# A change to a kernel

A Trainium2 kernel in Tile. Each change is traced through the code before it is run; then its result is given, and at the end why.

## The inputs

From the reference program:

~~~python
kernel_name = 'mk_gnn_ffn_d1_gnn_r8_61fc6c'
~~~

The reference program's inputs, by name, type and shape:

~~~text
x: float32 [384, 1024]
src: int32 [12288]
dst: int32 [12288]
edge_type_5: int32 [12288]
L0_gnn_edge_type_weights: float32 [4]
L0_gnn_wq: float32 [1024, 1024]
L0_gnn_bq: float32 [1024]
L0_gnn_wk: float32 [1024, 1024]
L0_gnn_bk: float32 [1024]
L0_gnn_wv: float32 [1024, 1024]
L0_gnn_bv: float32 [1024]
L0_gnn_wiq: float32 [1024, 1024]
L0_gnn_biq: float32 [1024]
L0_gnn_wik: float32 [1024, 1024]
L0_gnn_bik: float32 [1024]
L0_gnn_wiv: float32 [1024, 1024]
L0_gnn_biv: float32 [1024]
L0_gnn_wo: float32 [1024, 1024]
L0_gnn_bo: float32 [1024]
L0_ffn_w1_w: float32 [512, 1024]
L0_ffn_w1_s: float32 [512]
L0_ffn_w2_w: float32 [512, 1024]
L0_ffn_w2_s: float32 [512]
L0_ffn_h1_w: float32 [512, 512]
L0_ffn_h1_s: float32 [512]
L0_ffn_h2_w: float32 [512, 512]
L0_ffn_h2_s: float32 [512]
L0_ffn_w3_w: float32 [1024, 512]
L0_ffn_w3_s: float32 [1024]
~~~

## The kernel

This version passes the check below. Parts that the changes do not touch are left out, as marked.

~~~python
# ... lines 1 to 4 stand in the diff
from concourse.masks import make_identity
from concourse._compat import with_exitstack
FP = mybir.dt.float32
FR = mybir.dt.float32r
BF = mybir.dt.bfloat16
HF = mybir.dt.float16
I32 = mybir.dt.int32
U16 = mybir.dt.uint16
AF = mybir.ActivationFunctionType
ALU = mybir.AluOpType
N = 384
F = 1024
FH = 512
E = 12288
H = 16
D = 64
P = 128
NT = N // P
KF = F // P
KH = FH // P
NCOL = E // P
# ... lines 26 to 33 stand in the diff
FAR = 1e30
BQ, BK, BV, BIQ, BIK, W1S, W2S, H1S, H2S = 0, 8, 16, 24, 32, 40, 44, 48, 52
NVEC = 56
@with_exitstack
def gnn_ffn_kernel(ctx: ExitStack, tc: tile.TileContext, x, edges, etw, vecs, rows,
                   wq, wiq, wk, wik, wv, wiv, wo, w1, w2, h1, h2, w3, out):
    nc = tc.nc
    const = ctx.enter_context(tc.tile_pool(name="const", bufs=1))
    wpool = ctx.enter_context(tc.tile_pool(name="weights", bufs=4))
    act = ctx.enter_context(tc.tile_pool(name="act", bufs=1))
    stage = ctx.enter_context(tc.tile_pool(name="stage", bufs=2))
    small = ctx.enter_context(tc.tile_pool(name="small", bufs=4))
    ps_mm = ctx.enter_context(tc.tile_pool(name="ps_mm", bufs=2, space=bass.MemoryType.PSUM))
    engines = mybir.EngineType
    order = ctx.enter_context(ExitStack())
    order.enter_context(tc.manual_schedule(
        engines={engines.SP, engines.Activation, engines.DVE, engines.PE}))
    xs = act.tile([P, NT, F], FP, name="xs")
    for queue, c in ((nc.sync, slice(0, FH)), (nc.scalar, slice(FH, F))):
        queue.dma_start(xs[:, 0, c], x[:P, c])
    for t in (1, 2):
        nc.sync.dma_start(xs[:, t, :], x[t * P:(t + 1) * P, :])
    ed = const.tile([P, 3, NCOL], I32, name="ed")
    nc.scalar.dma_start(ed, edges)
    wt = const.tile([P, 4], FP, name="wt")
    vec = const.tile([P, NVEC], FP, name="vec")
    row = const.tile([P, 2, F], FP, name="row")
    def load_small():
        nc.sync.dma_start(vec, vecs)
        nc.sync.dma_start(wt, bass.AP(tensor=etw.tensor, offset=etw.offset, ap=[[0, P], [1, 4]]))
    biv = const.tile([P, KF], FP, name="biv")
    def load_rows():
        nc.sync.dma_start(row, bass.AP(tensor=rows.tensor, offset=rows.offset + F,
                                       ap=[[0, P], [F, 2], [1, F]]))
# ... lines 68 to 80 stand in the diff
                    v[:, :, a:b], src[:, c0 + a:c0 + b].rearrange("(k p) n -> p k n", p=P)))
                if a == 0 and between:
                    between()
            views.append(v)
            at += k * n
        return views
    ident = const.tile([P, P], FP, name="ident")
    make_identity(nc, ident)
    eps = const.tile([P, 1], FP, name="eps")
# ... lines 90 to 98 stand in the diff
        if st is None:
            st = small.tile([P, 2, 6], FP, name="st")
            for i in range(2):
                statistics(t, st, i)
        mv = small.tile([P, 2], FP, name="mv")
        nc.vector.bn_aggr(mv, st.rearrange("p a b -> p (a b)"))
        sd = small.tile([P, 1], FP, name="sd")
        nc.scalar.activation(sd, mv[:, 1:2], AF.Sqrt, bias=eps, scale=1.0)
        rs = small.tile([P, 1], FP, name="rs")
        nc.vector.reciprocal(rs, sd)
        mr = small.tile([P, 1], FP, name="mr")
        nc.vector.scalar_tensor_tensor(mr, mv[:, 0:1], -1.0, rs, op0=ALU.mult, op1=ALU.mult)
        return mv, rs, mr
    def layernorm(t, xn, st=None):
        mv, rs, mr = moments(t, st)
        nc.vector.tensor_scalar(xn[:, :FH], xs[:, t, :FH], mv[:, 0:1], rs,
                                op0=ALU.subtract, op1=ALU.mult)
        nc.scalar.activation(xn[:, FH:], xs[:, t, FH:], AF.Identity, bias=mr, scale=rs)
    def matmul_T(w, src, o):
        nk = w.shape[1]
        ps = ps_mm.tile([P, 512], FP, tag="mm", name="ps")
        for k in range(nk):
            nc.tensor.matmul(ps[:, :N], lhsT=w[:, k, o * P:(o + 1) * P], rhs=src[:, k, :],
                             start=(k == 0), stop=(k == nk - 1))
        return ps[:, :N]
    def matmul_R(w, src, t):
        nk = w.shape[1]
        ps = ps_mm.tile([P, 512], FP, tag="mm", name="ps")
        for k in range(nk):
            nc.tensor.matmul(ps[:, :w.shape[2]], lhsT=src[:, k, t * P:(t + 1) * P], rhs=w[:, k, :],
                             start=(k == 0), stop=(k == nk - 1))
        return ps[:, :w.shape[2]]
    halves = lambda name, w: [(f"{name}{i}", [(w, i * FH, (i + 1) * FH)]) for i in range(2)]
    plan = (halves("wq", wq) + halves("wiq", wiq) + halves("wv", wv) + halves("wiv", wiv)
            + halves("wk", wk) + halves("wik", wik) + halves("wo", wo))
    ffn = [("w1", [(w1, 0, FH)]), ("w2", [(w2, 0, FH)]),
           ("h12", [(h1, 0, FH), (h2, 0, FH)]), ("w3", [(w3, 0, F)])]
    early = []
# ... lines 137 to 143 stand in the diff
    lows = const.tile([P, len(pieces)], FP, name="lows")
    def inspect(raws):
        for raw in raws:
            at = lows.shape[1] - len(pieces)
            w, i = pieces.pop(0)
            nc.sync.dma_start(raw, bass.AP(tensor=w.tensor, offset=w.offset + i * P * F,
                                           ap=[[F, P], [1, F]]))
            low = raw.bitcast(U16).rearrange("p (f two) -> p f two", two=2)[:, :, 0]
            nc.scalar.activation(junk, low, AF.Copy, accum_out=lows[:, at:at + 1])
    q2T = act.tile([P, KF, N], FP, name="q2T")
    xT = act.tile([P, KF, N], FP, tag="xT", name="xT")
    with tc.tile_pool(name="edge", bufs=1) as ep, tc.tile_pool(name="krow", bufs=2) as krp, \
# ... lines 156 to 164 stand in the diff
        spare = ep.tile([P, CHUNK], FP, name="spare")
        nc.gpsimd.iota(spare, pattern=[[P, CHUNK]], base=CELLS, channel_multiplier=1,
                       allow_small_or_imprecise_dtypes=True)
        later = jp.bitcast(FP)
        bare = ep.tile([P, NT, N], FP, name="bare")
        edf = ep.tile([P, 2, NCOL], FP, name="edf")
        key = ep.tile([P, NCOL], FP, name="key")
        keyr = ep.tile([NCOL, P], FP, name="keyr")
        sp = ep.tile([P, 4, 4], FP, name="sp")
        sts = [small.tile([P, 2, 6], FP, name="st") for _ in range(NT)]
        mvs, sds, rss, mrs, xn = {}, {}, {}, {}, {}
        wide, narrow = slice(0, FH), slice(FH, F)
# ... lines 177 to 180 left out
        def deviation(t):
            mvs[t] = small.tile([P, 2], FP, name="mv")
            nc.vector.bn_aggr(mvs[t], sts[t].rearrange("p a b -> p (a b)"))
            sds[t] = small.tile([P, 1], FP, name="sd")
            nc.scalar.activation(sds[t], mvs[t][:, 1:2], AF.Sqrt, bias=eps, scale=1.0)
        def scales(t):
            rss[t] = small.tile([P, 1], FP, name="rs")
            nc.vector.reciprocal(rss[t], sds[t])
            mrs[t] = small.tile([P, 1], FP, name="mr")
            nc.vector.scalar_tensor_tensor(mrs[t], mvs[t][:, 0:1], -1.0, rss[t],
                                           op0=ALU.mult, op1=ALU.mult)
            xn[t] = stage.tile([P, F], FP, tag="stage", name="xn")
        def normal(t):
            nc.vector.tensor_scalar(xn[t][:, wide], xs[:, t, wide], mvs[t][:, 0:1], rss[t],
                                    op0=ALU.subtract, op1=ALU.mult)
            nc.scalar.activation(xn[t][:, narrow], xs[:, t, narrow], AF.Identity, bias=mrs[t],
                                 scale=rss[t])
        pts = {}
        def turned(t):
            for g in range(2):
                pts[t, g] = ps_up.tile([P, 4, P], FP, tag="up", name="pt")
                for i in range(4):
                    k = 4 * g + i
                    nc.tensor.transpose(pts[t, g][:, i, :], xn[t][:, k * P:(k + 1) * P], ident)
        def evicted(t, g, copy):
            copy(xT[:, 4 * g:4 * g + 4, t * P:(t + 1) * P], pts.pop((t, g)))
        with tc.tile_pool(name="ps_up", bufs=5, space=bass.MemoryType.PSUM) as ps_up:
# ... lines 208 to 218 left out
            evicted(0, 0, nc.scalar.copy)
# ... lines 220 to 222 left out
            evicted(0, 1, nc.scalar.copy)
# ... lines 224 to 229 left out
            evicted(1, 0, nc.scalar.copy)
            nc.vector.scalar_tensor_tensor(key, edf[:, 0, :], float(N), edf[:, 1, :],
                                           op0=ALU.mult, op1=ALU.add)
            turned(2)
            kt = ps_mm.tile([P, 512], FP, tag="mm", name="kt")
            nc.tensor.transpose(kt[:NCOL, :P], key, ident)
            evicted(1, 1, nc.scalar.copy)
            evicted(2, 0, nc.vector.tensor_copy)
            evicted(2, 1, nc.scalar.copy)
            nc.vector.tensor_copy(keyr, kt[:NCOL, :P])
            nc.sync.dma_start(keyd, keyr)
        nc.vector.scalar_tensor_tensor(sp[:, 0, :], wt, -1.0, wt, op0=ALU.mult, op1=ALU.max)
# ... lines 242 to 251 stand in the diff
        val = ep.tile([P, NCOL], FP, name="val")
        def values():
            ty = ep.tile([P, NCOL], I32, name="ty")
            nc.vector.tensor_scalar(ty, ed[:, 2, :], 3.0, None, op0=ALU.add)
            ty3 = ep.tile([P, NCOL], I32, name="ty3")
# ... lines 257 to 263 stand in the diff
        def keys(c0):
            n = min(CHUNK + DEEP - 1, NCOL - c0)
            kr = krp.tile([P, CHUNK + DEEP - 1, P], FP, tag="kr", name="kr")
            src = keyd[c0:c0 + n, :]
            nc.sync.dma_start(kr[:, :n, :], bass.AP(tensor=src.tensor, offset=src.offset,
                                                    ap=[[0, P], [P, n], [1, P]]))
            return kr.rearrange("p c j -> p (c j)")
        def flight(c):
            return DEEP if c // 16 in DENSE else DEEP - 1
        def targets(c0, krf):
            for j in range(CHUNK):
# ... lines 275 to 277 left out
                nc.vector.scalar_tensor_tensor(jk[:, :w], krf[:, j * P:j * P + w], key[:, c:c + 1],
                                               later[:, :w], op0=ALU.is_equal, op1=ALU.mult,
                                               accum_out=cnt[:, c:c + 1])
            s = slice(c0, c0 + CHUNK)
            lost = krp.tile([P, CHUNK], FP, tag="lost", name="lost")
            nc.vector.scalar_tensor_tensor(lost, cnt[:, s], 0.0, spare, op0=ALU.is_gt, op1=ALU.mult)
            nc.vector.tensor_tensor(cell[:, s], key[:, s], lost, op=ALU.max)
        sent = []
        def after(ins, earlier):
            tc.add_manual_dep(ins, earlier.name, mybir.DependencyInfo(
                mybir.DependencyClass.Sync, mybir.DependencyReason.DATA), reason="table")
        def scatter(c0):
            for c in range(c0, c0 + CHUNK):
                i = nc.gpsimd.indirect_dma_start(
                    out=tab, in_=val[:, c:c + 1], in_offset=None,
                    out_offset=bass.IndirectOffsetOnAxis(ap=cell[:, c:c + 1], axis=0)).ins
                for other in sent[max(c - flight(c) + 1, 0):]:
                    tc.declare_no_dep(i, other, reason="no cell in common")
# ... lines 296 to 302 stand in the diff
            c0 = next(asked, None)
            if c0 is not None:
                krs.append(keys(c0))
        def chunk(more=True):
            c0 = len(sent)
            targets(c0, krs.pop(0))
            if c0 == 0:
                values()
            scatter(c0)
            if more:
                ask()
        ask()
        ask()
        nc.sync.dma_start(cells, bare)
        def project(src, name, bias):
            dst = act.tile([P, KF, N], FP, tag="t", name=name, bufs=2)
            for half in range(2):
                (w,) = queue.pop(0)
                for i in range(4):
                    o = 4 * half + i
                    ps = matmul_T(w, src, i)
                    nc.scalar.activation(dst[:, o, :], ps, AF.Identity, bias=bias[:, o:o + 1])
                prefetch()
            return dst
        def minus(to, a, b):
            nc.vector.tensor_tensor(to, a, b, op=ALU.subtract)
        def quarters(src, n):
            return [src[:, k:k + HK, r:r + n] for r in (0, n) for k in (0, HK)]
        def row_sums(src, n, **place):
            sums = act.tile([P, 4, HK, n], FP, name="sums", **place)
            s1, s2, s3, s4 = (sums[:, i] for i in range(4))
            a11, a12, a21, a22 = quarters(src, n)
            minus(s3, a11, a21)
            nc.vector.tensor_add(s1, a21, a22)
            minus(s2, s1, a11)
            minus(s4, a12, s2)
            return s1, s2, s3, s4
        def blocks(at=0):
            left, right = queue[at][0], queue[at + 1][0]
# ... lines 342 to 353 stand in the diff
                for k in range(HK):
                    nc.tensor.matmul(ps[o // 2][:, o % 2, :HN], lhsT=w[:, k, o * P:(o + 1) * P],
# ... lines 356 to 362 stand in the diff
            c11, c12, c21, c22 = (dst[:, o:o + HK, r:r + HN] for r, o in
                                  ((0, 0), (0, HK), (HN, 0), (HN, HK)))
            def plus(to, ps, more):
                for p in range(2):
                    o = slice(2 * p, 2 * p + 2)
                    nc.vector.tensor_add(to[:, o, :], ps[p], more[:, o, :])
            def finish(to, ps, more, column):
                for o in range(4):
                    nc.vector.scalar_tensor_tensor(
                        to[:, o, :], ps[o // 2][:, o % 2, :], bias[:, column + o:column + o + 1],
                        more[:, o, :], op0=ALU.add, op1=ALU.add)
            m1 = product(b11, a11)
# ... lines 375 to 383 stand in the diff
            m2 = product(b21, a12)
            beside[2]()
            finish(c11, m2, c11, 0)
            minus(b21, b21, b11)
            m5 = product(b12, s1)
            plus(c12, m5, c12)
            finish(c22, m5, c21, HK)
            beside[3]()
            finish(c12, product(b22, s4), c12, HK)
            finish(c21, product(b21, a22), c21, 0)
            for _ in range(2):
                queue.pop(0)
                prefetch()
# ... lines 397 to 404 stand in the diff
            ask()
            chunk(False)
            prefetch()
            ask()
            sums_x = row_sums(xT, HN, tag="k2T")
# ... lines 410 to 425 stand in the diff
            def product_R(steps):
                ps = ps_st.tile([P, 512], FP, tag="st", name="ps")
                for i, (x, w) in enumerate(steps):
                    nc.tensor.matmul(ps, lhsT=x, rhs=w, start=i == 0, stop=i == len(steps) - 1)
                return ps
            def block(x, w):
                return product_R([(x[:, k, :], w[:, k, :]) for k in range(HK)])
            def last_tile(half):
# ... lines 434 to 449 stand in the diff
            add(c21, m7, c12)
            add(c11, m2, c11)
            minus(b21, b21, b11)
# ... lines 453 to 470 stand in the diff
    k2T = act.tile([P, KF, N], FP, tag="k2T", name="k2T")
    ps_ff = ctx.enter_context(tc.tile_pool(name="ps_ff", bufs=4, space=bass.MemoryType.PSUM))
    late = ctx.enter_context(tc.tile_pool(name="late", bufs=1))
# ... lines 474 to 484 stand in the diff
            inspect([raw[:, i, :] for i in range(NT)])
        inspect([stage.tile([P, F], FP, tag="stage", name="raw") for _ in range(n)])
    with tc.tile_pool(name="attn", bufs=1) as ap, \
            tc.tile_pool(name="ps_pt", bufs=2, space=bass.MemoryType.PSUM) as ps_pt:
# ... lines 489 to 506 stand in the diff
            for j in range(2):
                sc = bank("sc")
                r = slice(j * D, (j + 1) * D)
                nc.tensor.matmul(sc[:, :N], lhsT=q2T[r, pair, t * P:(t + 1) * P],
                                 rhs=k2T[r, pair, :], start=True, stop=True)
                out.append(sc)
            return out
        def exponentials(u, scs):
            t = u % NT
            es[u] = []
            dens[u] = small.tile([P, 2], FP, name="den")
# ... lines 518 to 524 stand in the diff
                es[u].append(e)
        def normalised(u):
            rd = small.tile([P, 2], FP, name="rd")
            nc.vector.reciprocal(rd, dens.pop(u))
            for j, e in enumerate(es[u]):
                nc.vector.tensor_scalar(e, e, rd[:, j:j + 1], None, op0=ALU.mult)
        def transposed(u):
            pair, t = divmod(u, NT)
            out = []
            for j, e in enumerate(es.pop(u)):
                pt = ps_pt.tile([P, NT, P], FP, tag="pt", name="pp")
                for m in range(NT):
                    nc.tensor.transpose(pt[:, m, :], e[:, m * P:(m + 1) * P], ident)
                out.append((pTs[pair % 2][:, j * NT:(j + 1) * NT, t * P:(t + 1) * P], pt))
            return out
        def weighted(pair):
            av = ps_mm.tile([P, 512], FP, tag="mm", name="av")
            for m in range(NT):
                for j in range(2):
                    h = 2 * pair + j
                    nc.tensor.matmul(av[j * D:(j + 1) * D, :N], lhsT=v2[:, m, h * D:(h + 1) * D],
                                     rhs=pTs[pair % 2][:, j * NT + m, :],
                                     start=(m == 0), stop=(m == NT - 1))
            nc.scalar.activation(aT[:, pair, :], av[:, :N], AF.Identity,
                                 bias=biv[:, pair:pair + 1])
        units = H // 2 * NT
# ... lines 551 to 561 stand in the diff
            for u, sc in zip(new, scs):
                exponentials(u, sc)
            if s >= 2 and max(slots[s - 2]) >= NT * pairs + NT - 1:
                weighted(pairs)
                pairs += 1
            for i in range(2):
                if i < len(old):
                    pt = transposed(old[i])
                    nc.vector.tensor_copy(*pt[0])
                    nc.scalar.copy(*pt[1])
# ... lines 572 to 600 stand in the diff
    def remainder(lo, full, hi):
        nc.vector.tensor_tensor(lo, full, hi.bitcast(FP), op=ALU.subtract)
    def transpose_x2(t):
        for g in range(2):
            pt = ps_out.tile([P, 4, P], FP, tag="out", name="pt")
            for i in range(4):
                k = 4 * g + i
                nc.tensor.transpose(pt[:, i, :], xn[:, t, k * P:(k + 1) * P], ident)
# ... lines 609 to 646 stand in the diff
            for n, (w, x, k) in enumerate(todo):
                nc.tensor.matmul(ps[:, rows], lhsT=w[:, k, o * P:(o + 1) * P], rhs=x[:, k, rows],
                                 start=n == 0, stop=n == len(todo) - 1)
        def products(w, src):
            return [(w, src[i], k) for i in parts for k in range(w.shape[1])]
        def accumulate(groups, nk):
            for k in range(nk):
                for ps, operands in groups:
                    for i in parts:
                        l, r = operands(i, k)
                        nc.tensor.matmul(ps, lhsT=l, rhs=r, start=(i, k) == (0, 0),
                                         stop=(i, k) == (len(parts) - 1, nk - 1))
        taken = []
        def bank():
            taken.append(len(taken) % 3)
            if taken[-1] == 2:
                return ps_mm.tile([P, 512], FP, tag="mm", name="ps")
            return ps_ff.tile([P, 512], FP, tag="ff", name="ps")
        if not fast:
            plan.extend(ffn)
            for _ in ffn:
                prefetch()
            (w1s,), (w2s,), h12, (w3s,) = [queue.pop(0) for _ in ffn]
            transpose_x2(NT - 1)
            x2T = [act.tile([P, KF, N], FP, tag="xT", name="x2T")]
            nc.vector.tensor_add(x2T[0], x2[0].bitcast(FP), x2[1].bitcast(FP))
        else:
            (w1s,), (w2s,) = early
            h12, (w3s,) = [load_w(*p, rounded=True) for p in ffn[2:]]
            x2T = x2
        def hidden():
            a = act.tile([P, KF, N], FR if fast else FP, tag="t", name="g", bufs=2)
            return [a[:, i * KH:(i + 1) * KH, :] for i in parts]
# ... lines 680 to 682 left out
        if fast:
            two, one = slice(0, 2 * P), slice(2 * P, N)
            for n, (o, w) in enumerate(order_ff[:3]):
                if n == 2:
                    transpose_x2(NT - 1)
                ahead[o, id(w)] = bank()
                mm_T(ahead[o, id(w)], products(w, x2T), o, two)
        for o in range(KH):
            ps = []
            for w in (w1s, w2s):
                p = ahead.get((o, id(w)))
                if p is None:
                    p = bank()
                    mm_T(p, products(w, x2T), o, slice(0, N))
# ... lines 697 to 705 stand in the diff
                nc.scalar.copy(g[0][:, o, :], full)
                remainder(g[1][:, o, :], full, g[0][:, o, :])
        loaded = small.tile([P, 1], FP, name="loaded")
        nc.scalar.activation(loaded, eps, AF.Gelu)
        for w, s in zip(h12, (H1S, H2S)):
            g2 = hidden()
            for some in (range(3), range(3, KH)):
                ps = [(bank()[:, :N], lambda i, k, o=o: (w[:, k, o * P:(o + 1) * P], g[i][:, k, :]))
# ... lines 714 to 720 stand in the diff
                        remainder(g2[1][:, o, :], full, g2[0][:, o, :])
            g = g2
        y = act.tile([P, NT, F], FP, tag="t", name="y", bufs=2)
        half = FH // 2
        ends = [(t, a, a + FH) for t in range(NT) for a in (0, FH)][:-1]
        ends += [(NT - 1, FH, FH + half), (NT - 1, FH + half, F)]
        for some in (ends[:3], *([e] for e in ends[3:])):
            ps = [(bank()[:, :b - a], lambda i, k, t=t, a=a, b=b: (
                g[i][:, k, t * P:(t + 1) * P], w3s[:, k, a:b])) for t, a, b in some]
            accumulate(ps, KH)
            for (t, a, b), (p, _) in zip(some, ps):
                nc.vector.tensor_mul(y[:, t, a:b], p, row[:, 1, a:b])
                nc.vector.tensor_add(y[:, t, a:b], y[:, t, a:b], xs[:, t, a:b])
                nc.sync.dma_start(out[t * P:(t + 1) * P, a:b], y[:, t, a:b])
    with tc.If(low_bits == 0, preferred_fallthrough_block=True) as exact:
# ... lines 736 to 739 left out
def kernel(**inputs):
    import numpy as np
    import concourse.bacc as bacc
    from concourse.bass_utils import run_bass_kernel_spmd
    a = {k: np.asarray(v) for k, v in inputs.items()}
# ... lines 745 to 748 left out
    ins = {
        "x": np.ascontiguousarray(a["x"]),
        "edges": np.ascontiguousarray(np.stack(
            [a[n].reshape(NCOL, P).T for n in ("src", "dst", "edge_type_5")], axis=1)),
        "etw": np.ascontiguousarray(g("edge_type_weights")),
        "vecs": np.ascontiguousarray(np.concatenate(
            [col(g(n)) for n in ("bq", "bk", "bv", "biq", "bik")]
            + [col(f(n)) for n in ("w1_s", "w2_s", "h1_s", "h2_s")], axis=1)),
        "rows": np.ascontiguousarray(np.stack([g("biv"), g("bo"), f("w3_s")])),
        **{n: T(g(n)) for n in ("wq", "wiq", "wk", "wik", "wv", "wiv", "wo")},
# ... lines 759 to 761 left out
    args = [nc.dram_tensor(f"in_{n}", v.shape, mybir.dt.from_np(v.dtype), kind="ExternalInput").ap()
            for n, v in ins.items()]
    out = nc.dram_tensor("out", (N, F), FP, kind="ExternalOutput").ap()
    with tile.TileContext(nc) as tc:
        gnn_ffn_kernel(tc, *args, out)
    r = run_bass_kernel_spmd(nc, [{f"in_{n}": v for n, v in ins.items()}], core_ids=[0])
    return r.results[0]["out"]
~~~

## The check

Each version is built for the chip and then run in the instruction-level simulator with its race detector on. The run must end, and the outputs must be finite and agree with the reference within bounds. A version can fail by a data race, a semaphore race, a deadlock, NaN or inf, wrong values, a read of memory that it has not written, or a refusal by the build. The simulator fills memory that was never written with NaN and refuses most reads of bytes that still belong to an earlier tile. Tile gives a tile its slot at its first write; tiles of one tag take their slots in the order in which the code first writes them, while other ready work may be reordered; a deadlock over slots is found when the kernel is built. The race detector takes semaphore waits and drains, with what follows from them, as order. Queue order serves between TensorE's matmuls and transposes, except in the row-tile case below; on another engine it does not order a compute instruction's write after an earlier compute instruction's read, whatever the distance. It also counts as data races, when nothing orders them, two engines on one PSUM bank and 32-partition quadrant, reads included; two matmuls from different row tiles of one tiling mode into one bank and quadrant; and two Pool instructions in which different Q7 cores both read or both write the same 16 partitions, the cores being counted from each operand's start partition. A wait on an engine's compute instruction covers its earlier compute instructions. Most reads of SBUF or PSUM bytes last written under another tensor's name are refused, padding included.

## Change 1, to the kernel above

~~~diff
--- before.py
+++ after.py
@@ -1,4 +1,5 @@
 from contextlib import ExitStack
+from itertools import chain
 import concourse.bass as bass
 import concourse.tile as tile
 from concourse import mybir
@@ -26,8 +27,7 @@
 HN = N // 2
 HK = KF // 2
 DEEP = 3
-DENSE = (0, 1, 2, 4)
-AHEAD = 3
+DENSE = (0, 1, 2, 4, 5)
 CHUNK = 8
 CELLS = N * N
 EPS = 1e-5
@@ -68,13 +68,13 @@
         with nc.allow_non_contiguous_dma(reason="a number per feature"):
             nc.sync.dma_start(biv, bass.AP(tensor=rows.tensor, offset=rows.offset,
                                            ap=[[1, P], [P, KF]]))
-    def load_w(name, parts, rounded=False, between=None):
+    def load_w(name, parts, rounded=False, late=False, between=None):
         w = wpool.tile([P, 8 * FH], FR if rounded else FP, tag="w", name=name)
         views, at = [], 0
         for src, c0, c1 in parts:
             k, n = src.shape[0] // P, c1 - c0
             v = w[:, at:at + k * n].rearrange("p (k n) -> p k n", k=k)
-            queue = nc.gpsimd if rounded else nc.sync
+            queue = nc.gpsimd if rounded or late else nc.sync
             cuts = (0, n // 2, n) if between else (0, n)
             for a, b in zip(cuts, cuts[1:]):
                 tc.keep_in_program_order(queue.dma_start(
@@ -90,9 +90,8 @@
     nc.vector.memset(eps, EPS)
     ones = const.tile([P, 1], FP, name="ones")
     nc.vector.memset(ones, 1.0)
-    negw = const.tile([P, 4], FP, name="negw")
-    biks = const.tile([P, KF], FP, name="biks")
-    nmask = const.tile([P, NT, N], FP, name="nmask")
+    w8 = const.tile([P, 4], FP, name="w8")
+    mask = const.tile([P, NT, N], FP, name="mask")
     def statistics(t, st, i):
         nc.vector.bn_stats(st[:, i, :], xs[:, t, i * FH:(i + 1) * FH])
     def moments(t, st=None):
@@ -137,7 +136,8 @@
     queue = []
     def prefetch(between=None):
         if plan:
-            queue.append(load_w(*plan.pop(0), between=between))
+            name, parts = plan.pop(0)
+            queue.append(load_w(name, parts, late=name[:2] == "wo", between=between))
     prefetch(load_small)
     pieces = [(w, i) for w in (w1, w2, h1, h2, w3)
               for i in range(w.shape[0] * w.shape[1] // (P * F))]
@@ -156,9 +156,9 @@
             tc.tile_pool(name="table", bufs=1, space=bass.MemoryType.DRAM) as dram:
         tab = dram.tile([CELLS + CHUNK * P, 1], FP, name="tab")
         keyd = dram.tile([NCOL, P], FP, name="keyd")
-        nc.gpsimd.memset(nmask, 0.0)
+        nc.gpsimd.memset(mask, 0.0)
         for t in range(NT):
-            nc.gpsimd.affine_select(nmask[:, t, :], nmask[:, t, :], pattern=[[1, N]], base=-t * P,
+            nc.gpsimd.affine_select(mask[:, t, :], mask[:, t, :], pattern=[[1, N]], base=-t * P,
                                     channel_multiplier=-1, compare_op=ALU.not_equal, fill=1.0)
         jp = ep.tile([P, DEEP * P], I32, name="jp")
         nc.gpsimd.iota(jp, pattern=[[1, DEEP * P]], base=0, channel_multiplier=-1)
@@ -242,10 +242,10 @@
         nc.scalar.activation(sp[:, 1, :], sp[:, 0, :], AF.Exp, scale=-1.0)
         nc.scalar.activation(sp[:, 2, :], sp[:, 1, :], AF.Ln, bias=1.0, scale=1.0)
         nc.vector.tensor_scalar(later, jp, 0.0, None, op0=ALU.is_gt)
-        nc.vector.tensor_scalar(bare, nmask, 0.0, FAR, op0=ALU.is_equal, op1=ALU.mult)
+        nc.vector.tensor_scalar(bare, mask, 0.0, -8.0 * FAR, op0=ALU.is_equal, op1=ALU.mult)
         nc.vector.scalar_tensor_tensor(sp[:, 3, :], wt, 0.0, sp[:, 2, :], op0=ALU.max, op1=ALU.add)
-        nc.vector.tensor_scalar(negw, sp[:, 3, :], -1.0, None, op0=ALU.mult)
-        nc.vector.scalar_tensor_tensor(bare, nmask, negw[:, 3:4], bare, op0=ALU.mult, op1=ALU.add)
+        nc.vector.tensor_scalar(w8, sp[:, 3, :], 8.0, None, op0=ALU.mult)
+        nc.vector.scalar_tensor_tensor(bare, mask, w8[:, 3:4], bare, op0=ALU.mult, op1=ALU.add)
         cells = tab[:CELLS, 0].rearrange("(t p m) -> p t m", t=NT, p=P)
         cnt = ep.tile([P, NCOL], FP, name="cnt")
         cell = ep.tile([P, NCOL], I32, name="cell")
@@ -257,7 +257,7 @@
             nc.vector.tensor_single_scalar(ty3, ty, 3, op=ALU.bitwise_and)
             for j in range(4):
                 vj = ep.tile([P, NCOL], FP, tag="vj", name="vj")
-                nc.vector.tensor_scalar(vj if j else val, ty3, float(j), negw[:, j:j + 1],
+                nc.vector.tensor_scalar(vj if j else val, ty3, float(j), w8[:, j:j + 1],
                                         op0=ALU.is_equal, op1=ALU.mult)
                 if j:
                     nc.vector.tensor_add(val, val, vj)
@@ -296,7 +296,6 @@
                 for other in sent[max(c - DEEP, 0):max(c - flight(c) + 1, 0)]:
                     after(i, other)
                 sent.append(i)
-        nc.vector.tensor_scalar(biks, vec[:, BIK:BIK + KF], -0.125, None, op0=ALU.mult)
         krs = []
         asked = iter(range(0, NCOL, CHUNK))
         def ask():
@@ -342,12 +341,13 @@
             return left[:, :HK, :], right[:, :HK, :], left[:, HK:, :], right[:, HK:, :]
         def third(at=0):
             b11, b12, b21, b22 = blocks(at)
-            t3 = tp.tile([P, HK, FH], FP, tag="t3", name="t3")
-            minus(t3, b22, b12)
-            return t3
-        def first():
-            b11, b12, b21, b22 = blocks()
-            minus(b12, b12, b11)
+            minus(b12, b22, b12)
+        def paired(w, g):
+            w = w.rearrange("p k (g h c) -> p k g h c", h=2, c=P)[:, :, g]
+            return [w[:, k:k + HK, :, h] for k in (0, HK) for h in (0, 1)]
+        def paired_third(w):
+            b11, b12, b21, b22 = paired(w, slice(0, 2))
+            minus(b12, b22, b12)
         def product(w, x):
             ps = [ps_st.tile([P, 2, 256], FP, tag="st", name="ps") for _ in range(2)]
             for o in range(4):
@@ -356,7 +356,7 @@
                                      rhs=x[:, k, :], start=(o % 2, k) == (0, 0),
                                      stop=(o % 2, k) == (1, HK - 1))
             return [p[:, :, :HN] for p in ps]
-        def project_fast(src, sums, t3, dst, bias, beside):
+        def project_fast(src, sums, dst, bias, beside):
             b11, b12, b21, b22 = blocks()
             s1, s2, s3, s4 = sums
             a11, a12, a21, a22 = quarters(src, HN)
@@ -375,9 +375,10 @@
             for p in range(2):
                 nc.scalar.copy(c11[:, 2 * p:2 * p + 2, :], m1[p])
             beside[0]()
-            m7 = product(t3, s3)
-            nc.vector.tensor_add(b11, b11, t3)
+            m7 = product(b12, s3)
+            nc.vector.tensor_add(b11, b11, b12)
             beside[1]()
+            minus(b12, b22, b11)
             m6 = product(b11, s2)
             plus(c12, m6, c11)
             plus(c21, m7, c12)
@@ -397,8 +398,7 @@
             return dst
         nothing = lambda: None
         inputs = [*range(HK, KF), *range(HK)]
-        with tc.tile_pool(name="third", bufs=1) as tp, \
-                tc.tile_pool(name="ps_st", bufs=6, space=bass.MemoryType.PSUM) as ps_st:
+        with tc.tile_pool(name="ps_st", bufs=6, space=bass.MemoryType.PSUM) as ps_st:
             prefetch()
             chunk(False)
             prefetch()
@@ -410,16 +410,13 @@
             chunk()
             load_rows()
             qT = project(xT, "qT", vec[:, BQ:])
-            t3 = third()
-            first()
+            third()
             chunk()
             sums_q = row_sums(qT, HN, tag="v2")
-            t3s = []
-            project_fast(qT, sums_q, t3, q2T, vec[:, BIQ:],
-                         [chunk, chunk, chunk, lambda: t3s.append(third(2))])
+            project_fast(qT, sums_q, q2T, vec[:, BIQ:],
+                         [nothing, lambda: (chunk(), chunk()), chunk, lambda: third(2)])
             vT = act.tile([P, KF, N], FP, tag="t", name="vT", bufs=2)
-            project_fast(xT, sums_x, t3s.pop(), vT, vec[:, BV:],
-                         [first, chunk, chunk, lambda: (t3s.append(third(2)), chunk())])
+            project_fast(xT, sums_x, vT, vec[:, BV:], [nothing, chunk, chunk, chunk])
             v2 = act.tile([P, NT, F], FP, tag="v2", name="v2")
             (a11, a12, a21, a22), (b11, b12, b21, b22) = quarters(vT, P), blocks()
             c11, c12, c21, c22 = (v2[:, t, c:c + FH] for t in (0, 1) for c in (0, FH))
@@ -434,16 +431,16 @@
                 return product_R([(vT[:, k, 2 * P:], queue[half][0][:, k, :]) for k in inputs])
             def add(to, ps, more):
                 nc.vector.tensor_add(to, ps, more)
-            t3 = t3s.pop()
             nc.scalar.copy(c11, block(a11, b11))
             s1, s2, s3, s4 = row_sums(vT, P, tag="t", bufs=2)
+            chunk()
+            nc.scalar.copy(v2[:, 2, FH:], last_tile(1))
+            third()
+            chunk()
             nc.scalar.copy(v2[:, 2, :FH], last_tile(0))
-            chunk()
-            nc.vector.tensor_add(b11, b11, t3)
-            nc.scalar.copy(v2[:, 2, FH:], last_tile(1))
-            chunk()
+            nc.vector.tensor_add(b11, b11, b12)
+            m7 = block(s3, b12)
             minus(b12, b22, b11)
-            m7 = block(s3, t3)
             m6 = block(s2, b11)
             m2 = block(a12, b21)
             add(c12, m6, c11)
@@ -453,18 +450,18 @@
             m5 = block(s1, b12)
             add(c12, m5, c12)
             add(c22, m5, c21)
-            t3 = third(2)
+            third(2)
             add(c12, block(s4, b22), c12)
             add(c21, block(a22, b21), c21)
             for _ in range(2):
                 queue.pop(0)
                 prefetch()
-            read = nc.gpsimd.dma_start(nmask, cells).ins
+            read = nc.gpsimd.dma_start(mask, cells).ins
             for i in sent[-DEEP:]:
                 after(read, i)
             biased = lambda t: lambda: nc.vector.tensor_add(xs[:, t, :], xs[:, t, :], row[:, 0, :])
             kT = act.tile([P, KF, N], FP, tag="t", name="kT", bufs=2)
-            project_fast(xT, sums_x, t3, kT, vec[:, BK:], [first, *(biased(t) for t in range(NT))])
+            project_fast(xT, sums_x, kT, vec[:, BK:], [biased(t) for t in range(NT)] + [lambda: paired_third(queue[2][0])])
     wik = [queue.pop(0)[0] for _ in range(2)]
     wos = [queue.pop(0)[0] for _ in range(2)]
     aT = act.tile([P, KF, N], FP, tag="xT", name="aT")
@@ -474,11 +471,15 @@
     junk = late.tile([P, F], BF, name="junk")
     def bank(name="ps"):
         return ps_ff.tile([P, 512], FP, tag="ff", name=name)
-    def out_steps(ps, t, half, k0, k1):
+    begun = {}
+    def out_steps(ps, t, half, k0, k1, end=KF, start=0):
         for k in range(k0, k1):
             nc.tensor.matmul(ps, lhsT=aT[:, k, t * P:(t + 1) * P], rhs=wos[half][:, k, :],
-                             start=k == 0, stop=k == KF - 1)
-        return k1
+                             start=k == start, stop=k == end - 1)
+    def begin(t, half, k0, k1):
+        ps, _, start = begun.get((t, half)) or (bank(), k0, k0)
+        out_steps(ps, t, half, k0, k1, start=start)
+        begun[t, half] = ps, k1, start
     def inspect_more(trio, n=0):
         if trio:
             raw = act.tile([P, NT, F], FP, tag="t", name="raw", bufs=2)
@@ -489,18 +490,51 @@
         pTs = [act.tile([P, KF, N], FP, tag="t", name="pTa", bufs=2),
                ap.tile([P, 2 * NT, N], FP, name="pTb")]
         es, dens = {}, {}
-        def project_k2():
-            for o in range(KF):
-                ps = ps_mm.tile([P, 512], FP, tag="mm", name="ps")
-                for k in inputs:
-                    nc.tensor.matmul(ps[:, :N], lhsT=wik[o // 4][:, k, o % 4 * P:(o % 4 + 1) * P],
-                                     rhs=kT[:, k, :], start=k == inputs[0], stop=k == inputs[-1])
-                    if k == inputs[-1]:
-                        nc.scalar.activation(k2T[:, o, :], ps[:, :N], AF.Identity,
-                                             bias=biks[:, o:o + 1], scale=-0.125)
-                        if o % 4 == 3:
-                            early.append(load_w(*ffn[o // 4], rounded=True))
-                    yield
+        s1, s2, s4 = (ap.tile([P, HK, HN], FP, name=f"s{i}") for i in (1, 2, 4))
+        a11, a12, a21, a22 = quarters(kT, HN)
+        def project_k2(half, g, lag):
+            b11, b12, b21, b22 = paired(wik[half], g)
+            c = k2T[:, 4 * half:4 * half + 4, :].rearrange("p (g h) n -> p g h n", h=2)[:, g]
+            c11, c12, c21, c22 = (c[:, :, h, r:r + HN] for r in (0, HN) for h in (0, 1))
+            n = g.stop - g.start
+            def copies(ps):
+                nc.scalar.copy(c11, ps)
+                nc.scalar.copy(c12, ps)
+                nc.vector.tensor_add(b11, b11, b12)
+            def finish(to, ps, more, h):
+                for i in range(n):
+                    o = BIK + 4 * half + 2 * (g.start + i) + h
+                    nc.vector.scalar_tensor_tensor(to[:, i, :], ps[:, i, :], vec[:, o:o + 1],
+                                                   more[:, i, :], op0=ALU.add, op1=ALU.add)
+            def m2(ps):
+                finish(c11, ps, c11, 0)
+                minus(b21, b21, b11)
+            def m7(ps):
+                nc.vector.tensor_add(c22, ps, c12)
+                minus(b12, b22, b11)
+            def m5(ps):
+                nc.vector.tensor_add(c12, ps, c12)
+                finish(c22, ps, c22, 1)
+            waiting = []
+            for w, x, use in ((b11, a11, copies), (b21, a12, m2),
+                              (b11, s2, lambda ps: nc.vector.tensor_add(c12, ps, c12)),
+                              (b12, a21, m7), (b21, a22, lambda ps: finish(c21, ps, c22, 0)),
+                              (b12, s1, m5), (b22, s4, lambda ps: finish(c12, ps, c12, 1))):
+                ps = ps_mm.tile([P, 2, 256], FP, tag="mm", name="ps")
+                for i in range(n):
+                    for k in range(HK):
+                        nc.tensor.matmul(ps[:, i, :HN], lhsT=w[:, k, i, :], rhs=x[:, k, :],
+                                         start=(i, k) == (0, 0), stop=(i, k) == (n - 1, HK - 1))
+                        if waiting and i * HK + k == lag - 1:
+                            waiting.pop()()
+                        yield
+                waiting.append(lambda ps=ps[:, :n, :HN], use=use: use(ps))
+                if lag == 0:
+                    waiting.pop()()
+            for left in waiting:
+                left()
+            if g.stop == 2:
+                early.append(load_w(*ffn[half], rounded=True))
         def scores(u):
             pair, t = divmod(u, NT)
             out = []
@@ -518,7 +552,7 @@
             for j, sc in enumerate(scs):
                 e = ap.tile([P, N], FP, tag="e", name="e", bufs=9)
                 lo = small.tile([P, 1], FP, name="lo")
-                nc.vector.tensor_tensor_reduce(e, sc[:, :N], nmask[:, t, :], 1.0, 3e38,
+                nc.vector.tensor_tensor_reduce(e, sc[:, :N], mask[:, t, :], -0.125, 3e38,
                                                op0=ALU.add, op1=ALU.min, accum_out=lo)
                 nc.scalar.activation(e, e, AF.Exp, bias=lo, scale=-1.0,
                                      accum_out=dens[u][:, j:j + 1])
@@ -551,11 +585,15 @@
         slots = [[0], *([u, u + 1] for u in range(1, units - 1, 2)), [units - 1]]
         loaded = small.tile([P, 1], FP, name="loaded")
         nc.scalar.activation(loaded, eps, AF.Exp)
-        k2 = project_k2()
-        done, pairs, left = 0, 0, (KF - AHEAD) * KF
-        for _ in range(AHEAD * KF):
-            next(k2)
-        begun = []
+        nc.vector.tensor_add(s1, a21, a22)
+        minus(s2, s1, a11)
+        for step, _ in enumerate(project_k2(0, slice(0, 2), 0)):
+            if step == 2 * HK:
+                minus(a21, a11, a21)
+                minus(s4, a12, s2)
+        paired_third(wik[1])
+        k2 = chain(*(project_k2(1, slice(g, g + 1), 3) for g in range(2)))
+        steps, done, pairs = 2 * 7 * HK, 0, 0
         for s, new in enumerate(slots):
             old = slots[s - 1] if s else []
             scs = [scores(u) for u in new]
@@ -572,29 +610,33 @@
                 if i < len(new):
                     normalised(new[i])
                 if i == 0:
-                    share = min(7 + -(-(left - 7) * s // (len(slots) - 3)), left) - done
+                    share = min(10 + -(-(steps - 10) * s // 8), steps) - done
                     for _ in range(share):
                         next(k2)
                     done += share
-                    if s >= len(slots) - 2:
-                        if not begun:
-                            begun.append((bank(), 0))
-                        ps, k = begun.pop()
-                        begun.append((ps, out_steps(ps, 0, 0, k, k + 3)))
-            if s in (1, 3, 5, 7, 9, 10):
+                    if done == steps:
+                        for _ in k2:
+                            pass
+                    if s in (9, 10):
+                        ps = ps_mm.tile([P, 512], FP, tag="mm", name="ps")
+                        out_steps(ps, 0, s - 9, 0, HK, HK)
+                        half = slice((s - 9) * FH, (s - 8) * FH)
+                        nc.vector.tensor_add(xs[:, 0, half], ps, xs[:, 0, half])
+                    elif s == 11:
+                        begin(0, 0, HK, HK + 2)
+                        begin(0, 1, HK, HK + 1)
+                    elif s == 12:
+                        begin(0, 0, HK + 2, KF - 1)
+                        begin(0, 1, HK + 1, KF - 1)
+            if s in (1, 2, 3, 4, 5, 7, 9, 10):
                 inspect_more(False, 1)
-        out_steps(begun[0][0], 0, 0, KF - 2, KF - 1)
-        begun = [(begun[0][0], KF - 1), (bank(), KF - 1)]
-        out_steps(begun[1][0], 0, 1, 0, KF - 2)
+        begin(1, 0, 0, KF - 1)
         pt = transposed(units - 1)
         nc.scalar.copy(*pt[0])
         nc.vector.tensor_copy(*pt[1])
-        out_steps(begun[1][0], 0, 1, KF - 2, KF - 1)
-        begun.append((bank(), 4))
-        out_steps(begun[2][0], 1, 0, 0, 4)
+        begin(1, 1, 0, 5)
         weighted(pairs)
-        out_steps(begun[2][0], 1, 0, 4, KF - 1)
-        begun[2] = (begun[2][0], KF - 1)
+        begin(1, 1, 5, KF - 1)
     ps_out = ctx.enter_context(tc.tile_pool(name="ps_out", bufs=2, space=bass.MemoryType.PSUM))
     xn = act.tile([P, NT, F], FP, tag="v2", name="xn")
     x2 = [act.tile([P, KF, N], FR, tag=tag, name="x2") for tag in ("q2T", "k2T")]
@@ -609,38 +651,43 @@
             hi, lo = (x[:, 4 * g:4 * g + 4, t * P:(t + 1) * P] for x in x2)
             nc.scalar.copy(hi, pt)
             remainder(lo, pt, hi)
-    def multiply_out(t, half):
-        ps, k = begun.pop(0) if begun else (bank(), 0)
-        out_steps(ps, t, half, k, KF)
+    def multiply_out(t, half, upto=KF):
+        if (t, half) not in begun:
+            begun[t, half] = bank(), 0, 0
+        ps, k, start = begun[t, half]
+        out_steps(ps, t, half, k, upto, start=start)
+        begun[t, half] = ps, upto, start
         return ps
     def add_out(ps, t, half, st):
         c = slice(half * FH, (half + 1) * FH)
         nc.vector.tensor_add(xs[:, t, c], ps, xs[:, t, c])
         statistics(t, st, half)
     inspect_more(True)
-    for t in range(NT):
+    for t in range(NT - 1):
         st = small.tile([P, 2, 6], FP, name="st")
-        add_out(multiply_out(t, 0), t, 0, st)
-        if t == 2:
-            transpose_x2(1)
-            fl = ps_mm.tile([P, 512], FP, tag="mm", name="fl")
-            nc.tensor.matmul(fl[:1, :1], lhsT=any_low, rhs=ones, start=True, stop=True)
-            flag = const.tile([1, 1], I32, name="flag")
-            nc.vector.tensor_copy(flag, fl[:1, :1])
-        ps = multiply_out(t, 1)
-        if t == 2:
-            low_bits = nc.values_load(flag[0:1, 0:1], min_val=0, max_val=P)
-        add_out(ps, t, 1, st)
+        for half in range(2):
+            add_out(multiply_out(t, half), t, half, st)
         layernorm(t, xn[:, t, :], st)
-        if t == 0:
-            inspect_more(True, 1)
-        elif t == 1:
-            transpose_x2(0)
-            inspect_more(True)
-            assert not pieces
-            any_low = small.tile([P, 1], FP, name="any_low")
-            nc.vector.tensor_reduce(any_low, lows, axis=mybir.AxisListType.X, op=ALU.max)
-            nc.vector.tensor_scalar(any_low, any_low, 1.0, None, op0=ALU.min)
+        inspect_more(t > 0, 2 - 2 * t)
+    assert not pieces
+    last = multiply_out(2, 0)
+    transpose_x2(0)
+    any_low = small.tile([P, 1], FP, name="any_low")
+    nc.vector.tensor_reduce(any_low, lows, axis=mybir.AxisListType.X, op=ALU.max)
+    nc.vector.tensor_scalar(any_low, any_low, 1.0, None, op0=ALU.min)
+    st = small.tile([P, 2, 6], FP, name="st")
+    add_out(last, 2, 0, st)
+    multiply_out(2, 1, HK)
+    transpose_x2(1)
+    fl = ps_mm.tile([P, 512], FP, tag="mm", name="fl")
+    nc.tensor.matmul(fl[:1, :1], lhsT=any_low, rhs=ones, start=True, stop=True)
+    flag = const.tile([1, 1], I32, name="flag")
+    nc.vector.tensor_copy(flag, fl[:1, :1])
+    last = multiply_out(2, 1)
+    low_bits = nc.values_load(flag[0:1, 0:1], min_val=0, max_val=P)
+    add_out(last, 2, 1, st)
+    layernorm(2, xn[:, 2, :], st)
+    ffp = ctx.enter_context(tc.tile_pool(name="ffp", bufs=2))
     def rest(fast):
         parts = range(2 if fast else 1)
         def mm_T(ps, todo, o, rows):
@@ -697,9 +744,9 @@
                 else:
                     mm_T(p, products(w, x2T), o, one)
                 ps.append(p[:, :N])
-            sl = stage.tile([P, N], FP, tag="sl", name="sl")
+            sl = ffp.tile([P, N], FP, tag="sl", name="sl")
             nc.scalar.activation(sl, ps[0], AF.Silu, scale=vec[:, W1S + o:W1S + o + 1])
-            full = stage.tile([P, N], FP, tag="gf", name="gf") if fast else g[0][:, o, :]
+            full = ffp.tile([P, N], FP, tag="gf", name="gf") if fast else g[0][:, o, :]
             nc.vector.scalar_tensor_tensor(full, ps[1], vec[:, W2S + o:W2S + o + 1], sl,
                                            op0=ALU.mult, op1=ALU.mult)
             if fast:
@@ -714,7 +761,7 @@
                       for o in some]
                 accumulate(ps, KH)
                 for o, (p, _) in zip(some, ps):
-                    full = stage.tile([P, N], FP, tag="gf", name="gf") if fast else g2[0][:, o, :]
+                    full = ffp.tile([P, N], FP, tag="gf", name="gf") if fast else g2[0][:, o, :]
                     nc.scalar.activation(full, p, AF.Gelu, scale=vec[:, s + o:s + o + 1])
                     if fast:
                         nc.vector.tensor_copy(g2[0][:, o, :], full)
~~~

### Trace

1. The hunks in order.
 - Imports: `chain`. Constants: `DENSE` gains 5, `AHEAD` goes.
 - `load_w` gains `late`, which sends `wo` through the gpsimd queue.
 - `negw`, `biks`, `nmask` become `w8` and `mask`; the `biks` write goes.
 - `third` works in place in `b12`; `first` and the pool `third` go; `paired` and `paired_third` are new.
 - `project_fast` uses `b12` for T3, then T1. The chunk calls and the `v2` code are reordered.
 - `out_steps`/`begin` keep a dict `begun`.
 - `project_k2` becomes a seven-product generator with tag "mm" PSUM tiles and a `lag`, plus tiles `s1`, `s2`, `s4` in `ap`.
 - Softmax takes scale -0.125. The slot loop gets new shares. The output projection tail is rewritten. `ffp` holds "sl" and "gf".

2. Does the sign change hold? Old: scores times -0.125 plus `nmask`, then exp(lo - e). New: `(sc + mask) * -0.125`, with `w8 = 8*w` and `bare = -8*FAR`. The product gives -w and +FAR, as before. Consistent.

3. Are twelve chunks still issued (96 / 8)? Two `chunk(False)`, one before `qT`, one after `third()`, then in the q2T call 2 + 1, in the vT call 3, and in v2 2: 12. `read` follows them, as needed. For `DENSE` with 5, `flight(c)` gives 3 for columns 80 to 95; the comparison width `w` is in left-out lines, so that is left there.

4. In-place T3: `minus(b12, b22, b12)` gives T3; `m7 = product(b12, s3)`; `b11 + b12` gives B11+B22-B12 = T2; `minus(b12, b22, b11)` gives B12-B11 = T1, used by `m5`. In v2, `last_tile(1)` reads `queue[1]` before `third()`, and `last_tile(0)` reads `queue[0]` before `b11` changes. No operand is spoiled early.

5. The algebra of `project_k2`. `copies` puts P1 in c11 and c12 and T2 in b11. `m2` finishes c11 and makes b21-T2. P6 goes to c12 (U2). `m7` sets c22 = U3 and b12 = T1. c21 = U3 plus A22(B21-T2). `m5` gives U4 and c22. The last adds S4·B22. `a21` becomes S3 at step 8, the first matmul of the second product, ahead of the fourth product that reads it. `s4` is written there too, well before the seventh. Values come out right.

6. Is `k2T` ready for each pair? Half 0 covers pairs 0 to 3. Pair 4 starts at unit 12, in slot s=6, with 39 steps done after s=5; group 0 needs its 29th `next` for the final use. Pair 6 starts at unit 18, s=9; all 56 are drained at s=8. That closes.

7. PSUM slots of tag "mm": `ps_mm` has `bufs=2`. How many tiles does the generator hold across a yield with `lag=3`? Each n=1 product has 4 matmuls. The earlier product's use runs at `i * HK + k == lag - 1`, i.e. the third matmul. Paused after the first or second matmul of a later product, two tiles are live: the previous one, whose reader has not been issued, and the current one. Paused after the third or fourth, one is live.

8. Pauses: `min(10 + -(-(steps - 10) * s // 8), steps)` with steps = 56 gives:
 - s=0: 10
 - s=1: 16
 - s=2: 10+12 = 22
 - s=3: 28
 - s=4: 33
 - s=5: 39
 - s=6: 45
 - s=7: 51
 - s=8: 56
 After 22 steps the sixth product (matmuls 21 to 24) stands at its second matmul. The fifth, `(b21, a22, ... finish(c21, ps, c22, 0))`, is still in `waiting`. Both slots are held.

9. Who else takes "mm" there? `av = ps_mm.tile([P, 512], FP, tag="mm", name="av")` in `weighted`. Its condition at s=3, pairs=0 is `max(slots[1]) = 2 >= 2`, true, and it precedes the `for i in range(2)` loop that resumes `k2`. So `av` is first written while the tiles of products 5 and 6 are live. It needs a slot that only the fifth product's `finish` on VectorE frees. That `finish` is issued by the first `next(k2)` of s=3, whose matmul is number 23.

10. Can `finish` run ahead? Before it in code stand `pt = transposed(old[0])` and `nc.vector.tensor_copy(*pt[0])`. The copy waits for TensorE transposes, which stand behind `av`'s matmuls. The opening lines enter `tc.manual_schedule(engines={SP, Activation, DVE, PE})`, so both engines keep code order. The cycle is: av matmul waits for `finish` (slot release); `finish` stands behind `tensor_copy` on VectorE; `tensor_copy` waits for transposes; the transposes stand behind av on TensorE. The Trainium skill gives VectorE a strict FIFO queue and lets only LDWEIGHTS pass matmuls on TensorE, so hardware does not break it.

11. Is the manual schedule still in force here? `order` is a separate stack. No printed line from the edge section to the attention loop closes it; only a left-out line could, and none is assumed. The old generator kept a single "mm" tile across a yield, since its activation was issued before the yield of the last matmul; `weighted` then always found the second slot. The same clash recurs at s=5: 33 steps is the first matmul of group 1's second product, and `weighted` for pair 1 fires as `max(slots[3]) = 6 >= 5`.

12. Remaining places. At s=9 and 10 the "mm" tile of `out_steps` comes after `k2` is drained, and each is read at once by VectorE. Bank (0, half) sums start at HK with `start=k == start`, while the first half is already added into `xs`: complete. Up to the end of the attention block `begun` holds four "ff" banks: (0,0), (0,1), (1,0), (1,1), though `scores` shares banks through a helper; `scs` banks of the last slots are released by their softmax reads. `s1`, `s2`, `s4` carry distinct names and are written before use. `copies` reads its bank on ScalarE only.

13. Weighing: values and operand hazards close. The slot cycle at s=3 follows from fixed counts and does not depend on timing, given code order on TensorE and VectorE. The expected outcome is that the build finds a deadlock over the two "mm" slots. The doubt left is whether the manual order is released in an unseen line.

Verdict before the run: it deadlocks (chance of passing: 14 in 100).

### Result

The version deadlocked.

~~~text
DeadlockException: Deadlock detected!
Tile w2_2170 (needed by I-2171, InstDMACopy from kernel.py::80) is waiting for a slot of tag 'w' of pool 'weights' (bufs=4); all of that tag's slots are held by w1_1598, wik1_1324, wo0_1485, wo1_1487.
Tile av_1784 (needed by I-1785, InstMatmult from kernel.py::579) is waiting for a slot of tag 'mm' of pool 'ps_mm' (bufs=2); all of that tag's slots are held by ps_1731, ps_1738.
Tile raw_1972 (needed by I-1973, InstDMACopy from kernel.py::149) is waiting for a slot of tag 'stage' of pool 'stage' (bufs=2); all of that tag's slots are held by raw_1830, raw_1895.
If the tiles on a line above must be live at the same time, raise bufs= for their tag or give some of them another tag.
  line 812, in kernel: with tile.TileContext(nc) as tc:
~~~

## Trying a fix

Steps 7 to 11 found this: `av_1784` waits for tag 'mm' while `ps_1731` and `ps_1738` are products 5 and 6 of the generator. Here the use is to be issued before any yield that leaves a second tile live: the lag becomes 1, which also covers s=5.

~~~diff
--- before.py
+++ after.py
@@ -593,5 +593,5 @@
                 minus(s4, a12, s2)
         paired_third(wik[1])
-        k2 = chain(*(project_k2(1, slice(g, g + 1), 3) for g in range(2)))
+        k2 = chain(*(project_k2(1, slice(g, g + 1), 1) for g in range(2)))
         steps, done, pairs = 2 * 7 * HK, 0, 0
         for s, new in enumerate(slots):
~~~

With lag 1 the earlier product's use is issued after the next product's first matmul and before its yield, so every pause leaves one `mm` tile unread and `av` finds the other slot. Operands changed by the uses are read only by later products. The `w` and `stage` lines look like followers of the same block. The remaining risk is a fault in the tail or races that the check had not reached. Chance of passing: 77 in 100.

The patched version passed the check.

The pass confirms the cycle of steps 7 to 11 and the one-argument patch, though not on a chip. It cures the fault: the second half's uses, except that of each group's seventh product, are now issued after the first matmul of the next product. Given up are two matmuls of slack before each of them; the seventh product's use stands where it stood, after the last yield of its group. The forecast's "read only by later products" is false: `minus(b21, b21, b11)` and `minus(b12, b22, b11)` read the changed `b11` on VectorE.

## Why change 1 failed

A slot of a tag is freed only by the uses of its tile, so where the engines keep code order, those uses must not be held up, on their own engine or through what stands before them there, by work that waits for the slot. The rule comes from the code and the deadlock message: with `bufs=2`, the generator may hold only one unread `mm` tile at a pause that `weighted` follows with no use issued in between, or `av` finds no slot. After the 10 steps of s=0 two tiles are unread as well, but `weighted` does not run at s=1, so that pause does no harm. Before the change its reader was issued within the same resumption as the last matmul, which kept that margin. The `w` and `stage` lines are consequences: the patch touches neither pool.

On a chip. The build stops while the instructions are being ordered, so no program exists and nothing reaches a chip.

The trace in hindsight. The cause was reached. Steps 7 to 10 decided it, and their counts hold on a recount. The result settles the doubt of steps 11 and 13: the order was still in force, which had rested on unseen lines. The clash at s=5 in step 11 was never reached on its own, since the build stopped; the patched version covers it with the same argument. Step 3 leaves the comparison width open; the patched version passed with it unchanged. The trace did not foresee the message's `w` and `stage` lines.

To carry over. When a generator interleaved with other work defers the reader of a PSUM tile past a yield, count the live tiles of that tag at each pause that another user of the tag follows. Where the engines keep code order, check that this user finds a free slot, or that the deferred reader does not stand behind work that waits for it.
